# A change to a kernel

A Trainium2 kernel in Tile for eight cores. Each change is traced through the code before it is run; then its result is given, and at the end why.

## The inputs

From the reference program:

~~~python
kernel_name = 'mk_adj_preln_d4_adj_r2_9d6167'
~~~

The reference program's inputs, by name, type and shape, before any split over the cores:

~~~text
x: bfloat16 [4096, 128]
adj: bfloat16 [4096, 4096]
L0_gnn_t: bfloat16 [1]
L0_gnn_alpha: bfloat16 [1]
L0_gnn_W: bfloat16 [128, 128]
L0_gnn_b: bfloat16 [128]
L1_gnn_ff0_w: bfloat16 [2, 128, 128]
L1_gnn_ff1_w: bfloat16 [2, 128, 128]
L1_gnn_attn_w: bfloat16 [2, 256]
L1_gnn_g1: bfloat16 [128]
L1_gnn_b1: bfloat16 [128]
L1_gnn_g2: bfloat16 [128]
L1_gnn_b2: bfloat16 [128]
L2_gnn_cmt_weight: bfloat16 [4096]
L2_gnn_W: bfloat16 [128, 128]
L2_gnn_a: bfloat16 [256]
~~~

## The kernel

This version passes the check below. Lines that stand in the diff are not repeated here, as marked.

~~~python
from concourse import mybir
import concourse.bass as bass
BF = mybir.dt.bfloat16
F32 = mybir.dt.float32
ALU = mybir.AluOpType
# ... lines 6 to 32 stand in the diff
        aw = sb.tile([128, 2, 2], BF, name="aw")
# ... lines 34 to 86 stand in the diff
            T.transpose(p[:], ff0[:, k, :], ident[:])
            S.copy(R[:, 0:128], p[:])
# ... lines 89 to 326 stand in the diff
~~~

## The check

Each version is built for the chip and then run in the instruction-level simulator with its race detector on. The run must end, and the outputs must be finite and agree with the reference within bounds. A version can fail by a data race, a semaphore race, a deadlock, NaN or inf, wrong values, a read of memory that it has not written, or a refusal by the build. The simulator fills memory that was never written with NaN and refuses most reads of bytes that still belong to an earlier tile. Tile gives a tile its slot at its first write; tiles of one tag take their slots in the order in which the code first writes them, while other ready work may be reordered; a deadlock over slots is found when the kernel is built.

## Change 1, to the kernel above

~~~diff
--- before.py
+++ after.py
@@ -6,27 +6,45 @@
 ACT = mybir.ActivationFunctionType
 GROUPS = [list(range(8))]
 PW = 132
+BIG = 1e30
+SYNC = mybir.DependencyInfo(mybir.DependencyClass.Sync, mybir.DependencyReason.DATA)
 def input_shard_spec():
-    return {}
+    return {"x": (("core_a", "core_b", "hbm"), None)}
 def kernel(tc, ins, outs):
     nc = tc.nc
     V, S, G, T = nc.vector, nc.scalar, nc.gpsimd, nc.tensor
     adj, x = ins["adj"], ins["x"]
-    pid = nc.sync.partition_id()
     with tc.sbuf_pool(name="sb", bufs=1) as sb, tc.sbuf_pool(name="wk", bufs=2) as wk, \
-            tc.psum_pool(name="pacc", bufs=1) as pacc, tc.psum_pool(name="pm", bufs=2) as pm:
+            tc.psum_pool(name="pacc", bufs=1) as pacc, tc.psum_pool(name="pm", bufs=4) as pm:
+        def bank(dt=F32, n=512):
+            return pm.tile([128, n], dt, name="bank")
+        def acc4():
+            return pacc.tile([128, 4, 512], F32, name="acc4")
         x_own = sb.tile([128, 4, 128], BF, name="x_own")
-        nc.sync.dma_start(out=x_own[:], in_=x[bass.ds(pid * 512, 512), :].rearrange("(p q) f -> p q f", q=4))
+        nc.scalar.dma_start(out=x_own[:], in_=x[:, :].rearrange("(p q) f -> p q f", q=4))
+        w0 = sb.tile([128, 128], BF, name="w0")
+        nc.scalar.dma_start(out=w0[:], in_=ins["L0_gnn_W"][:, :])
+        pid = nc.sync.partition_id()
         A = sb.tile([128, 4, 4096], BF, name="A", tag="A")
         arow = adj[bass.ds(pid * 512, 512), :].rearrange("(p q) c -> p q c", q=4)
-        for c in range(4):
-            nc.sync.dma_start(out=A[:, :, c * 1024:(c + 1) * 1024], in_=arow[:, :, c * 1024:(c + 1) * 1024])
+        a_dma = [nc.sync.dma_start(out=A[:, :, c * 512:(c + 1) * 512], in_=arow[:, :, c * 512:(c + 1) * 512]) for c in range(8)]
         ccol = adj[:, bass.ds(pid * 512, 512)].rearrange("(r p q) c -> r p q c", r=8, q=4)
+        bb = sb.tile([128, 128], BF, name="bb")
+        nc.scalar.dma_start(out=bb[:], in_=ins["L0_gnn_b"][:].unsqueeze(0).broadcast_to((128, 128)))
+        al = sb.tile([128, 1], BF, name="al")
+        nc.scalar.dma_start(out=al[:], in_=ins["L0_gnn_alpha"][:].unsqueeze(0).broadcast_to((128, 1)))
+        ident = sb.tile([128, 128], BF, name="ident")
+        V.memset(ident[:], 0.0)
+        G.affine_select(out=ident[:], in_=ident[:], pattern=[[-1, 128]], compare_op=ALU.not_equal, fill=1.0, base=0, channel_multiplier=1)
+        cst = sb.tile([128, 4], F32, name="cst")
+        V.memset(cst[:, 0:1], 1e-5)
+        V.memset(cst[:, 1:2], 1e-10)
+        V.memset(cst[:, 2:3], -1.0)
+        eps, eps2, m1 = cst[:, 0:1], cst[:, 1:2], cst[:, 2:3]
         def load_small(ap, shape, name):
             t = sb.tile(shape, BF, name=name)
-            nc.scalar.dma_start(out=t[:], in_=ap)
+            nc.gpsimd.dma_start(out=t[:], in_=ap)
             return t
-        w0 = load_small(ins["L0_gnn_W"][:, :], [128, 128], "w0")
         ff0 = load_small(ins["L1_gnn_ff0_w"][:, :, :].rearrange("k o f -> o k f"), [128, 2, 128], "ff0")
         ff1 = load_small(ins["L1_gnn_ff1_w"][:, :, :].rearrange("k o f -> o k f"), [128, 2, 128], "ff1")
         w2 = load_small(ins["L2_gnn_W"][:, :], [128, 128], "w2")
@@ -34,53 +52,125 @@
         a2 = sb.tile([128, 2], BF, name="a2")
         gb = sb.tile([128, 4], BF, name="gb")
         with nc.allow_non_contiguous_dma(reason="tiny vectors"):
-            nc.scalar.dma_start(out=aw[:], in_=ins["L1_gnn_attn_w"][:, :].rearrange("k (s c) -> c k s", s=2))
-            nc.scalar.dma_start(out=a2[:], in_=ins["L2_gnn_a"][:].rearrange("(s c) -> c s", s=2))
+            nc.gpsimd.dma_start(out=aw[:], in_=ins["L1_gnn_attn_w"][:, :].rearrange("k (s c) -> c k s", s=2))
+            nc.gpsimd.dma_start(out=a2[:], in_=ins["L2_gnn_a"][:].rearrange("(s c) -> c s", s=2))
             for i, n in enumerate(["g1", "b1", "g2", "b2"]):
-                nc.scalar.dma_start(out=gb[:, i:i + 1], in_=ins["L1_gnn_" + n][:].unsqueeze(1))
-        b0row = sb.tile([1, 128], BF, name="b0row")
-        nc.scalar.dma_start(out=b0row[:], in_=ins["L0_gnn_b"][:].unsqueeze(0))
-        al = sb.tile([128, 1], BF, name="al")
-        nc.scalar.dma_start(out=al[:], in_=ins["L0_gnn_alpha"][:].unsqueeze(0).broadcast_to((128, 1)))
-        ident = sb.tile([128, 128], BF, name="ident")
-        V.memset(ident[:], 0.0)
-        G.affine_select(out=ident[:], in_=ident[:], pattern=[[-1, 128]], compare_op=ALU.not_equal, fill=1.0, base=0, channel_multiplier=1)
-        eps = sb.tile([128, 1], F32, name="eps")
-        V.memset(eps[:], 1e-5)
-        m1 = sb.tile([128, 1], F32, name="m1")
-        V.memset(m1[:], -1.0)
-        ones_row = sb.tile([1, 128], BF, name="ones_row")
-        V.memset(ones_row[:], 1.0)
-        al32 = sb.tile([128, 1], F32, name="al32")
-        V.tensor_copy(al32[:], al[:])
-        al1 = sb.tile([128, 1], F32, name="al1")
-        V.tensor_scalar(out=al1[:], in0=al32[:], scalar1=-1.0, scalar2=1.0, op0=ALU.mult, op1=ALU.add)
-        def bank(dt=F32, n=512):
-            return pm.tile([128, n], dt, name="bank")
-        def acc4():
-            return pacc.tile([128, 4, 512], F32, name="acc4")
-        def two():
-            return pacc.tile([128, 4, 256], F32, name="two")
+                nc.gpsimd.dma_start(out=gb[:, i:i + 1], in_=ins["L1_gnn_" + n][:].unsqueeze(1))
+        def bc(t):
+            return t.unsqueeze(2).broadcast_to((128, 4, 128))
+        def stats(src, mv, q):
+            st = wk.tile([128, 6], F32, name="st", bufs=4)
+            V.bn_stats(st[:], src)
+            V.bn_aggr(mv[:, q, :], st[:])
+        def send(ev, pay):
+            with tc.collective(replica_groups=GROUPS, shared_outs=[ev[:]], sems=1) as cc:
+                inc = cc.remote_dma_broadcast_einops(ev[:], pay, remote_sem=cc.sems[0], repeat="R p f -> S p R f")
+                cc.wait_inc(cc.sems[0], inc, acquire=[ev[:]])
+        def evset(name, w=PW, n=4):
+            return [sb.tile([128, 8, w], BF, name=f"{name}{i}", tag=f"ev{w}_{i}", bufs=2 if w == PW else 1) for i in range(n)]
+        def rsqrt(mvv, name, bias):
+            sd = wk.tile([128, 4], F32, name="sd")
+            S.activation(out=sd[:], in_=mvv, func=ACT.Sqrt, bias=bias, scale=1.0)
+            rs = sb.tile([128, 4], F32, name=name)
+            V.reciprocal(rs[:], sd[:])
+            return rs
+        p = bank(BF, 128)
+        T.transpose(p[:], w0[:], ident[:])
+        w0T = sb.tile([128, 128], BF, name="w0T")
+        S.copy(w0T[:], p[:])
+        al2 = sb.tile([128, 2], F32, name="al2")
+        V.tensor_copy(al2[:, 0:1], al[:])
+        V.tensor_scalar(out=al2[:, 1:2], in0=al2[:, 0:1], scalar1=-1.0, scalar2=1.0, op0=ALU.mult, op1=ALU.add)
+        ab = sb.tile([128, 2, 128], F32, name="ab")
+        V.tensor_scalar(out=ab[:, 0, :], in0=bb[:], scalar1=al2[:, 0:1], scalar2=None, op0=ALU.mult)
+        al1e = sb.tile([128, 1], F32, name="al1e")
+        V.tensor_scalar(out=al1e[:], in0=al2[:, 1:2], scalar1=1e-30, scalar2=None, op0=ALU.add)
+        V.tensor_scalar(out=ab[:, 1, :], in0=bb[:], scalar1=al1e[:], scalar2=None, op0=ALU.mult)
+        mv0 = sb.tile([128, 4, 2], F32, name="mv0")
+        g0 = sb.tile([128, 4, 128], BF, name="g0")
+        for q in range(4):
+            stats(x_own[:, q, :], mv0, q)
+            V.tensor_scalar(out=g0[:, q, :], in0=x_own[:, q, :], scalar1=mv0[:, q, 0:1], scalar2=0.0, op0=ALU.subtract, op1=ALU.max)
+        rs0 = rsqrt(mv0[:, :, 1], "rs0", eps)
+        ra = sb.tile([128, 2, 4], F32, name="ra")
+        V.tensor_scalar(out=ra[:, 0, :], in0=rs0[:], scalar1=al2[:, 0:1], scalar2=None, op0=ALU.mult)
+        V.tensor_scalar(out=ra[:, 1, :], in0=rs0[:], scalar1=al2[:, 1:2], scalar2=None, op0=ALU.mult)
+        pay0 = sb.tile([128, 4, PW], BF, name="pay0")
+        own0 = sb.tile([128, 4, PW], BF, name="own0")
+        V.tensor_copy(pay0[:, :, 128:129], al2[:, 0:1].unsqueeze(1).broadcast_to((128, 4, 1)))
+        V.tensor_copy(own0[:, :, 128:129], al1e[:].unsqueeze(1).broadcast_to((128, 4, 1)))
+        V.memset(pay0[:, :, 129:132], 0.0)
+        ev0 = evset("ev0")
+        pt = bank(BF, 512)
+        pv0 = bank()
+        for q in range(4):
+            T.transpose(pt[:, q * 128:(q + 1) * 128], g0[:, q, :], ident[:])
+        gT0 = sb.tile([128, 512], BF, name="gT0")
+        V.tensor_copy(gT0[:, 0:256], pt[:, 0:256])
+        S.copy(gT0[:, 256:512], pt[:, 256:512])
+        for q in range(4):
+            T.matmul(pv0[:, q * 128:(q + 1) * 128], gT0[:, q * 128:(q + 1) * 128], w0T[:], start=True, stop=True)
+        last = None
+        for q in range(4):
+            last = V.scalar_tensor_tensor(out=pay0[:, q, 0:128], in0=pv0[:, q * 128:(q + 1) * 128], scalar=ra[:, 0, q:q + 1], in1=ab[:, 0, :], op0=ALU.mult, op1=ALU.add)
+            send(ev0[q], pay0[:, q, :])
+            if q == 1:
+                for c in range(2, 8):
+                    tc.add_manual_dep(a_dma[c].ins, last.ins.name, SYNC, reason="broadcast first")
+        for q in range(4):
+            V.scalar_tensor_tensor(out=own0[:, q, 0:128], in0=pv0[:, q * 128:(q + 1) * 128], scalar=ra[:, 1, q:q + 1], in1=ab[:, 1, :], op0=ALU.mult, op1=ALU.add)
+        adjT = sb.tile([128, 32, 512], BF, name="adjT", tag="adjT")
+        maskT = sb.tile([128, 32, 512], BF, name="maskT")
+        Av = A[:].rearrange("i q (r p s) -> i q r s p", r=8, s=4)
+        o0 = acc4()
+        def l0_mm(r, qs, ss, first, stop):
+            for q in qs:
+                for s in ss:
+                    T.matmul(o0[:, q, 0:129], adjT[:, s * 8 + r, q * 128:(q + 1) * 128], ev0[s][:, r, 0:129], start=False, stop=stop and s == 3)
+        def l0_tr(r):
+            for s in range(4):
+                pb = bank(BF, 512)
+                for q in range(4):
+                    T.transpose(pb[:, q * 128:(q + 1) * 128], Av[:, q, r, s, :], ident[:])
+                if s % 2 == 0:
+                    V.tensor_copy(adjT[:, s * 8 + r, :], pb[:])
+                else:
+                    S.copy(adjT[:, s * 8 + r, :], pb[:])
+        LAG = 2
+        for r in range(8):
+            l0_tr(r)
+            if r == LAG:
+                for q in range(4):
+                    T.matmul(o0[:, q, 0:129], ident[:], own0[:, q, 0:129], start=True, stop=False)
+            if r >= LAG:
+                l0_mm(r - LAG, range(4), range(4), False, False)
+        for r in range(8 - LAG, 8):
+            l0_mm(r, range(4), range(4), False, r == 7)
         def tr(in_, name):
             p = bank(BF, 128)
             T.transpose(p[:], in_, ident[:])
             t = sb.tile([128, 128], BF, name=name)
             S.copy(t[:], p[:])
             return t
-        w0T = tr(w0[:], "w0T")
-        b0row4 = sb.tile([1, 4, 128], BF, name="b0row4")
-        V.tensor_copy(b0row4[:], b0row[:].unsqueeze(1).broadcast_to((1, 4, 128)))
         g32 = sb.tile([128, 4], F32, name="g32")
         V.tensor_copy(g32[:], gb[:])
         Lg = sb.tile([128, 128], BF, name="Lg")
-        V.memset(Lg[:], 0.0)
-        V.tensor_scalar(out=Lg[:], in0=ident[:], scalar1=g32[:, 0:1], scalar2=None, op0=ALU.mult)
-        row127 = sb.tile([128, 128], BF, name="row127")
-        V.tensor_scalar(out=row127[:], in0=ident[:, 127:128].broadcast_to((128, 128)), scalar1=g32[:, 0:1], scalar2=None, op0=ALU.mult)
-        V.tensor_sub(Lg[:], Lg[:], row127[:])
+        Lc = sb.tile([128, 128], BF, name="Lc")
+        tmpw = wk.tile([128, 128], F32, name="tmpw", bufs=1)
+        V.tensor_sub(tmpw[:], ident[:], ident[:, 127:128].broadcast_to((128, 128)))
+        V.tensor_scalar(out=Lg[:], in0=tmpw[:], scalar1=g32[:, 0:1], scalar2=None, op0=ALU.mult)
         V.tensor_copy(Lg[:, 127:128], gb[:, 1:2])
-        Wp, wsrep, ff1g, brow = [], [], [], []
-        wd = sb.tile([128, 2], BF, name="wd")
+        V.tensor_scalar(out=tmpw[:], in0=ident[:], scalar1=-1.0 / 128, scalar2=None, op0=ALU.add)
+        V.tensor_scalar(out=Lc[:], in0=tmpw[:], scalar1=g32[:, 0:1], scalar2=None, op0=ALU.mult)
+        C2 = sb.tile([128, 128], BF, name="C2")
+        V.tensor_copy(C2[:], tmpw[:])
+        b1rep = sb.tile([128, 128], BF, name="b1rep")
+        V.tensor_copy(b1rep[:], gb[:, 1:2].broadcast_to((128, 128)))
+        b2rep = sb.tile([128, 128], BF, name="b2rep")
+        V.tensor_copy(b2rep[:], gb[:, 3:4].broadcast_to((128, 128)))
+        Wp, ff1c, br1 = [], [], []
+        wc = sb.tile([128, 4], BF, name="wc")
+        gbias = sb.tile([128, 2], F32, name="gbias")
         for k in range(2):
             R = sb.tile([128, 130], BF, name=f"R{k}")
             p = bank(BF, 128)
@@ -89,238 +179,281 @@
             p = bank(F32, 2)
             T.matmul(p[:], ff0[:, k, :], aw[:, k, :], start=True, stop=True)
             V.tensor_copy(R[:, 128:130], p[:])
-            p = bank(F32, 130)
-            T.matmul(p[:], Lg[:], R[:], start=True, stop=True)
+            p = bank(F32, 128)
+            T.matmul(p[:], Lg[:], R[:, 0:128], start=True, stop=True)
             W = sb.tile([128, 129], BF, name=f"Wp{k}")
-            V.tensor_copy(W[:, 0:128], p[:, 0:128])
+            S.copy(W[:, 0:128], p[:])
             V.tensor_copy(W[:, 128:129], ident[:, 127:128])
             Wp.append(W)
-            ws = sb.tile([128, 128], BF, name=f"wsrep{k}")
-            V.tensor_copy(ws[:], p[:, 128:129].broadcast_to((128, 128)))
-            wsrep.append(ws)
-            V.tensor_copy(wd[:, k:k + 1], p[:, 129:130])
+            p = bank(F32, 4)
+            T.matmul(p[:, 0:2], Lc[:], R[:, 128:130], start=True, stop=True)
+            V.tensor_copy(wc[:, k:4:2], p[:, 1::-1] if False else p[:, 0:2])
+            p = bank(F32, 4)
+            T.matmul(p[:, 0:2], b1rep[:], R[:, 128:130], start=True, stop=True)
+            cs2 = wk.tile([128, 2], F32, name="cs2")
+            V.tensor_copy(cs2[:], p[:, 0:2])
+            V.tensor_tensor(out=gbias[:, k:k + 1], in0=cs2[:, 0:1], in1=cs2[:, 1:2], op=ALU.add)
             fT = tr(ff1[:, k, :], f"ff1T{k}")
-            f1 = sb.tile([128, 128], BF, name=f"ff1g{k}")
-            V.tensor_scalar(out=f1[:], in0=fT[:], scalar1=g32[:, 2:3], scalar2=None, op0=ALU.mult)
-            ff1g.append(f1)
+            fg = wk.tile([128, 128], BF, name="fg")
+            V.tensor_scalar(out=fg[:], in0=fT[:], scalar1=g32[:, 2:3], scalar2=None, op0=ALU.mult)
             p = bank(F32, 128)
-            T.matmul(p[0:1, :], gb[:, 3:4], fT[:], start=True, stop=True)
-            br = sb.tile([1, 4, 128], BF, name=f"brow{k}")
-            V.tensor_scalar(out=br[:], in0=p[0:1, :].unsqueeze(1).broadcast_to((1, 4, 128)), scalar1=1.0, scalar2=None, op0=ALU.add)
-            brow.append(br)
+            T.matmul(p[:], C2[:], fg[:], start=True, stop=True)
+            fc = sb.tile([128, 128], BF, name=f"ff1c{k}")
+            S.copy(fc[:], p[:])
+            ff1c.append(fc)
+            p = bank(F32, 128)
+            T.matmul(p[:], b2rep[:], fT[:], start=True, stop=True)
+            br = sb.tile([128, 128], F32, name=f"br{k}")
+            V.tensor_scalar(out=br[:], in0=p[:], scalar1=1.0, scalar2=None, op0=ALU.add)
+            br1.append(br)
+        V.tensor_scalar(out=gbias[:], in0=gbias[:], scalar1=-0.99, scalar2=None, op0=ALU.mult)
         w2T = tr(w2[:], "w2T")
-        W2 = sb.tile([128, 129], BF, name="W2")
+        W2 = sb.tile([128, 130], BF, name="W2")
         V.tensor_copy(W2[:, 0:128], w2[:])
         p = bank(F32, 2)
         T.matmul(p[:], w2T[:], a2[:], start=True, stop=True)
-        V.tensor_copy(W2[:, 128:129], p[:, 1:2])
-        ws2 = sb.tile([128, 128], BF, name="ws2")
-        V.tensor_copy(ws2[:], p[:, 0:1].broadcast_to((128, 128)))
-        def bc(t):
-            return t.unsqueeze(2).broadcast_to((128, 4, 128))
-        def ln(src, out, relu):
-            st = wk.tile([128, 4, 6], F32, name="st")
-            mv = wk.tile([128, 4, 2], F32, name="mv")
-            sd = wk.tile([128, 4], F32, name="sd")
-            rs = wk.tile([128, 4], F32, name="rs")
-            for q in range(4):
-                V.bn_stats(st[:, q, :], src[:, q, :])
-            for q in range(4):
-                V.bn_aggr(mv[:, q, :], st[:, q, :])
-            S.activation(out=sd[:], in_=mv[:, :, 1], func=ACT.Sqrt, bias=eps[:], scale=1.0)
-            V.reciprocal(rs[:], sd[:])
-            for q in range(4):
-                V.tensor_scalar(out=out[:, q, :], in0=src[:, q, :], scalar1=mv[:, q, 0:1], scalar2=rs[:, q:q + 1], op0=ALU.subtract, op1=ALU.mult)
-            if relu:
-                V.tensor_scalar(out=out, in0=out, scalar1=0.0, scalar2=None, op0=ALU.max)
-        def transpose4(src, name):
-            p = bank(BF, 512)
-            for q in range(4):
-                T.transpose(p[:, q * 128:(q + 1) * 128], src[:, q, :], ident[:])
-            t = sb.tile([128, 512], BF, name=name)
-            V.tensor_copy(t[:, 0:256], p[:, 0:256])
-            S.copy(t[:, 256:512], p[:, 256:512])
-            return t
-        def exchange(pays):
-            evs = [sb.tile([128, 8, 4 * pays[0].shape[2]], BF, name=f"ev{exchange.n}_{i}", tag="ev", bufs=3) for i in range(len(pays))]
-            exchange.n += 1
-            for ev, pay in zip(evs, pays):
-                with tc.collective(replica_groups=GROUPS, shared_outs=[ev[:]], sems=1) as cc:
-                    inc = cc.remote_dma_broadcast_einops(ev[:], pay[:].rearrange("p q f -> p (q f)"), remote_sem=cc.sems[0], repeat="R p f -> S p R f")
-                    cc.wait_inc(cc.sems[0], inc, acquire=[ev[:]])
-            return evs
-        exchange.n = 0
-        def recip_guard(src, n):
-            z = wk.tile([128, 4], F32, name="rg_z")
-            d = wk.tile([128, 4], F32, name="rg_d")
-            V.tensor_scalar(out=z[:], in0=src, scalar1=0.0, scalar2=None, op0=ALU.is_equal)
-            V.tensor_tensor(out=d[:], in0=src, in1=z[:], op=ALU.add)
-            V.reciprocal(d[:], d[:])
-            o = sb.tile([128, 4], F32, name=n)
-            V.tensor_tensor(out=o[:], in0=d[:], in1=z[:], op=ALU.subtract)
-            return o
-        pay0 = sb.tile([128, 4, PW], BF, name="pay0")
-        V.memset(pay0[:], 1.0)
-        ln(x_own[:], pay0[:, :, 0:128], True)
-        h0b = sb.tile([128, 4, 128], F32, name="h0b")
-        V.tensor_scalar(out=h0b[:], in0=pay0[:, :, 0:128], scalar1=al1[:], scalar2=None, op0=ALU.mult)
-        (ev0,) = exchange([pay0])
-        adjT = sb.tile([128, 32, 512], BF, name="adjT")
-        maskT = sb.tile([128, 32, 512], BF, name="maskT")
-        Av = A[:].rearrange("i q (r p s) -> i q r s p", r=8, s=4)
-        for r in range(8):
-            for s2 in range(2):
-                p = bank(BF, 1024)
-                for ds in range(2):
-                    for q in range(4):
-                        T.transpose(p[:, (ds * 4 + q) * 128:(ds * 4 + q + 1) * 128], Av[:, q, r, s2 * 2 + ds, :], ident[:])
-                dst = adjT[:, 4 * r + 2 * s2:4 * r + 2 * s2 + 2, :].rearrange("p a b -> p (a b)")
-                if s2 == 0:
-                    V.tensor_copy(dst, p[:])
-                else:
-                    S.copy(dst, p[:])
-            V.tensor_scalar(out=maskT[:, 4 * r:4 * r + 4, :], in0=adjT[:, 4 * r:4 * r + 4, :], scalar1=0.0, scalar2=None, op0=ALU.is_gt)
-        o0 = acc4()
-        for t in range(32):
-            for q in range(4):
-                T.matmul(o0[:, q, 0:129], adjT[:, t, q * 128:(q + 1) * 128], ev0[:, t // 4, (t % 4) * PW:(t % 4) * PW + 129], start=t == 0, stop=t == 31)
+        V.tensor_copy(W2[:, 128:130], p[:])
+        for s in range(4):
+            V.tensor_scalar(out=maskT[:, s * 8:s * 8 + 8, :], in0=adjT[:, s * 8:s * 8 + 8, :], scalar1=0.0, scalar2=None, op0=ALU.is_gt)
         vpid = nc.vector.partition_id()
         msave = sb.tile([128, 4, 512], BF, name="msave")
-        eye4 = wk.tile([128, 4, 512], BF, name="eye4", tag="Tt")
+        eye4 = wk.tile([128, 4, 512], BF, name="eye4", bufs=1)
         V.memset(eye4[:], 0.0)
         for q in range(4):
             V.tensor_copy(eye4[:, q, q * 128:(q + 1) * 128], ident[:])
-        V.tensor_copy(msave[:], maskT[:, bass.ds(vpid * 4, 4), :])
-        V.tensor_tensor(out=maskT[:, bass.ds(vpid * 4, 4), :], in0=msave[:], in1=eye4[:], op=ALU.max)
-        deg = wk.tile([128, 4], F32, name="deg")
-        V.tensor_scalar(out=deg[:], in0=o0[:, :, 128], scalar1=al32[:], scalar2=al1[:], op0=ALU.mult, op1=ALU.add)
-        dinv = recip_guard(deg[:], "dinv")
-        u32 = wk.tile([128, 4, 128], F32, name="u32", tag="fa")
-        V.scalar_tensor_tensor(out=u32[:], in0=o0[:, :, 0:128], scalar=al32[:], in1=h0b[:], op0=ALU.mult, op1=ALU.add)
-        u = wk.tile([128, 4, 128], BF, name="u", tag="ba")
-        V.tensor_tensor(out=u[:], in0=u32[:], in1=bc(dinv[:]), op=ALU.mult)
-        uT = transpose4(u[:], "uT")
-        y = bank()
-        for q in range(4):
-            T.matmul(y[:, q * 128:(q + 1) * 128], uT[:, q * 128:(q + 1) * 128], w0T[:], start=q == 0, stop=False, skip_group_check=True)
-        T.matmul(y[:], ones_row[:], b0row4[:].rearrange("p a b -> p (a b)"), start=False, stop=True, skip_group_check=True)
+        mview = maskT[:].rearrange("p (s r) i -> p s r i", s=4)
+        mown = mview[:, :, bass.ds(vpid, 1), :]
+        V.tensor_copy(msave[:].unsqueeze(2), mown)
+        V.tensor_tensor(out=mown, in0=msave[:].unsqueeze(2), in1=eye4[:].unsqueeze(2), op=ALU.max)
+        dinv = sb.tile([128, 4], F32, name="dinv")
         x1 = sb.tile([128, 4, 128], F32, name="x1")
-        V.scalar_tensor_tensor(out=x1[:], in0=y[:].rearrange("p (q f) -> p q f", q=4), scalar=0.0, in1=x_own[:], op0=ALU.max, op1=ALU.add)
-        h1 = sb.tile([128, 4, 128], BF, name="h1")
-        ln(x1[:], h1[:], True)
-        xt = sb.tile([128, 4, 128], BF, name="xt")
-        ln(h1[:], xt[:], False)
-        V.memset(xt[:, :, 127:128], 1.0)
-        xT = transpose4(xt[:], "xT")
-        pd = bank(F32, 8)
-        for q in range(4):
-            T.matmul(pd[:, 2 * q:2 * q + 2], xT[:, q * 128:(q + 1) * 128], wd[:], start=True, stop=True)
-        pdv = pd[:].rearrange("p (q k) -> p q k", k=2)
+        mv1 = sb.tile([128, 4, 2], F32, name="mv1")
+        mv1g = sb.tile([128, 4, 2], F32, name="mv1g")
+        g1 = sb.tile([128, 4, 128], BF, name="g1")
+        gT1 = sb.tile([128, 512], BF, name="gT1")
+        pt = bank(BF, 512)
+        pd = bank(F32, 16)
+        V.reciprocal(dinv[:], o0[:, :, 128])
+        for q in range(4):
+            t2 = wk.tile([128, 128], F32, name="t2")
+            S.activation(out=t2[:], in_=o0[:, q, 0:128], func=ACT.Relu, scale=dinv[:, q:q + 1])
+            V.tensor_tensor(out=x1[:, q, :], in0=t2[:], in1=x_own[:, q, :], op=ALU.add)
+            stats(x1[:, q, :], mv1, q)
+            V.tensor_scalar(out=g1[:, q, :], in0=x1[:, q, :], scalar1=mv1[:, q, 0:1], scalar2=0.0, op0=ALU.subtract, op1=ALU.max)
+            T.transpose(pt[:, q * 128:(q + 1) * 128], g1[:, q, :], ident[:])
+            S.copy(gT1[:, q * 128:(q + 1) * 128], pt[:, q * 128:(q + 1) * 128])
+            T.matmul(pd[:, 4 * q:4 * q + 4], gT1[:, q * 128:(q + 1) * 128], wc[:], start=True, stop=True)
+            stats(g1[:, q, :], mv1g, q)
+        wv = wk.tile([128, 4], F32, name="wv")
+        V.scalar_tensor_tensor(out=wv[:], in0=mv1[:, :, 1], scalar=1e-5, in1=mv1g[:, :, 1], op0=ALU.mult, op1=ALU.add)
+        r2 = rsqrt(wv[:], "r2", eps2)
+        ds = sb.tile([128, 4, 4], F32, name="ds")
+        V.tensor_tensor(out=ds[:], in0=pd[:].rearrange("p (q n) -> p q n", n=4), in1=r2[:].unsqueeze(2).broadcast_to((128, 4, 4)), op=ALU.mult)
+        pay1 = [sb.tile([128, 4, PW], BF, name=f"pay1_{k}") for k in range(2)]
         Fp = sb.tile([128, 4, 2], F32, name="Fp")
-        S.activation(out=Fp[:], in_=pdv, func=ACT.Exp, scale=0.01)
-        pays = []
-        for k in range(2):
-            pay = sb.tile([128, 4, PW], BF, name=f"pay1_{k}")
-            V.memset(pay[:], 0.0)
-            S.activation(out=pay[:, :, 128:129], in_=pdv[:, :, k:k + 1], func=ACT.Exp, scale=0.99)
-            V.tensor_tensor(out=pay[:, :, 0:128], in0=xt[:], in1=bc(Fp[:, :, k]), op=ALU.mult)
-            pays.append(pay)
+        S.activation(out=Fp[:], in_=ds[:, :, 2:4], func=ACT.Exp, scale=0.01)
+        rF = sb.tile([128, 4, 2], F32, name="rF")
+        V.tensor_tensor(out=rF[:], in0=Fp[:], in1=r2[:].unsqueeze(2).broadcast_to((128, 4, 2)), op=ALU.mult)
+        for k in range(2):
+            G.memset(pay1[k][:, :, 129:132], 0.0)
+            S.activation(out=pay1[k][:, :, 127:128], in_=Fp[:, :, k:k + 1], func=ACT.Copy)
+            S.activation(out=pay1[k][:, :, 128:129], in_=ds[:, :, 2 + k:3 + k], func=ACT.Exp, scale=0.99)
+        ev1 = [evset("ev1a"), evset("ev1b")]
+        Gc = sb.tile([128, 2, 4], BF, name="Gc")
+        for k in range(2):
+            S.activation(out=Gc[:, k, :], in_=ds[:, :, k], func=ACT.Exp, scale=-0.99, bias=gbias[:, k:k + 1])
+        for k in range(2):
+            for q in range(4):
+                V.tensor_scalar(out=pay1[k][:, q, 0:127], in0=g1[:, q, 0:127], scalar1=mv1g[:, q, 0:1], scalar2=rF[:, q, k:k + 1], op0=ALU.subtract, op1=ALU.mult)
+                send(ev1[k][q], pay1[k][:, q, :])
         Gk = []
         for k in range(2):
             ps = bank()
-            T.matmul(ps[:], wsrep[k][:], xT[:], start=True, stop=True)
+            for q in range(4):
+                T.matmul(ps[:, q * 128:(q + 1) * 128], Gc[:, k, q:q + 1].broadcast_to((128, 128)), ident[:], start=True, stop=True)
             g = sb.tile([128, 512], BF, name=f"G{k}")
-            S.activation(out=g[:], in_=ps[:], func=ACT.Exp, scale=-0.99)
+            S.copy(g[:], ps[:])
             Gk.append(g)
-        ev1 = exchange(pays)
         C = sb.tile([128, 32, 512], BF, name="C", tag="A")
         for r in range(8):
             nc.sync.dma_start(out=C[:, 4 * r:4 * r + 4, :], in_=ccol[r])
+        rs1 = rsqrt(mv1[:, :, 1], "rs1", eps)
+        h1 = sb.tile([128, 4, 128], BF, name="h1")
         x1m = sb.tile([128, 4, 128], F32, name="x1m")
+        for q in range(4):
+            G.tensor_scalar(out=h1[:, q, :], in0=g1[:, q, :], scalar1=rs1[:, q:q + 1], scalar2=1.0, op0=ALU.mult, op1=ALU.mult)
         G.tensor_scalar(out=x1m[:], in0=x1[:], scalar1=1.0, scalar2=-1.0, op0=ALU.mult, op1=ALU.add)
-        def weights(g, ev, col, r, pool_tt):
-            Tt = wk.tile([128, 4, 512], BF, name="Tt")
-            for q in range(4):
-                V.tensor_scalar(out=Tt[:, q, :], in0=g[:], scalar1=ev[:, r, q * PW + col:q * PW + col + 1], scalar2=None, op0=ALU.max)
-            Pt = wk.tile([128, 4, 512], BF, name="Pt", bufs=3)
-            (G if pool_tt else V).tensor_tensor(out=Pt[:], in0=Tt[:], in1=maskT[:, 4 * r:4 * r + 4, :], op=ALU.mult)
+        RELU, POOL, DVE = "relu", "pool", "dve"
+        def produce(kind, g, ev, col, s, h):
+            n = produce.n % 8
+            produce.n += 1
+            Tt = Pt = TP[:, 4 * n:4 * n + 4, :]
+            for j in range(4):
+                c = ev[s][:, 4 * h + j, col:col + 1]
+                if kind == RELU:
+                    S.activation(out=Tt[:, j, :], in_=g[:], func=ACT.Relu, scale=-1.0, bias=c)
+                elif kind == POOL:
+                    G.tensor_scalar(out=Tt[:, j, :], in0=g[:], scalar1=BIG, scalar2=c, op0=ALU.min, op1=ALU.max)
+                else:
+                    V.tensor_scalar(out=Tt[:, j, :], in0=g[:], scalar1=c, scalar2=None, op0=ALU.max)
+            V.tensor_tensor(out=Pt, in0=Tt, in1=maskT[:, s * 8 + 4 * h:s * 8 + 4 * h + 4, :], op=ALU.mult)
             return Pt
+        produce.n = 0
+        TP = sb.tile([128, 32, 512], BF, name="TP", tag="adjT")
+        KINDS = [DVE, RELU, POOL, RELU, POOL, DVE, RELU, POOL]
+        ORDER = [0, 1, 2, 3, 5, 4, 6, 7]
         o1 = acc4()
         xacc = x1m
-        for k in range(2):
-            for r in range(8):
-                Pt = weights(Gk[k], ev1[k], 128, r, r in (2, 5))
-                for q in range(4):
-                    T.matmul(o1[:, k, :], ev1[k][:, r, q * PW:q * PW + 128], Pt[:, q, :], start=(r == 0 and q == 0), stop=(r == 7 and q == 3))
+        mv2 = sb.tile([128, 4, 2], F32, name="mv2")
+        g2 = sb.tile([128, 4, 128], BF, name="g2")
+        for k in range(2):
+            ev = ev1[k]
+            Ps = {}
+            relus = [i for i in range(8) if KINDS[i] == RELU]
+            for n, i in enumerate(relus):
+                for j in range(4):
+                    t = (i // 2) * 8 + 4 * (i % 2) + j
+                    T.matmul(o1[:, 2 + k, :], ev[i // 2][:, 4 * (i % 2) + j, 0:128], maskT[:, t, :], start=n == 0 and j == 0, stop=n == len(relus) - 1 and j == 3)
+            for i in range(8):
+                Ps[i] = produce(KINDS[i], Gk[k], ev, 128, i // 2, i % 2)
+            for n, i in enumerate(ORDER):
+                for j in range(4):
+                    T.matmul(o1[:, k, :], ev[i // 2][:, 4 * (i % 2) + j, 0:128], Ps[i][:, j, :], start=n == 0 and j == 0, stop=n == 7 and j == 3)
+            GM = wk.tile([128, 512], F32, name="GM", bufs=1)
+            V.tensor_tensor(out=GM[:], in0=o1[:, 2 + k, :], in1=Gk[k][:], op=ALU.mult)
             ob = wk.tile([128, 512], BF, name="ob")
-            S.copy(ob[:], o1[:, k, :])
-            pp = two()
-            for q in range(4):
-                T.matmul(pp[:, q, 0:129], ob[:, q * 128:(q + 1) * 128], Wp[k][:], start=True, stop=True)
+            pp = [bank(F32, 258) for _ in range(2)]
+            mva = sb.tile([128, 4, 2], F32, name=f"mva{k}")
             rz = wk.tile([128, 4], F32, name="rz")
-            V.reciprocal(rz[:], pp[:, :, 128])
-            att = wk.tile([128, 4, 128], F32, name="att", tag="fa")
-            V.tensor_tensor(out=att[:], in0=pp[:, :, 0:128], in1=bc(rz[:]), op=ALU.mult)
-            V.tensor_tensor(out=att[:], in0=att[:], in1=h1[:], op=ALU.add)
-            an = wk.tile([128, 4, 128], BF, name="an", tag="ba")
-            ln(att[:], an[:], False)
-            anT = transpose4(an[:], f"anT{k}")
+            att = wk.tile([128, 4, 128], BF, name="att")
+            pt = bank(BF, 512)
+            aT = wk.tile([128, 512], BF, name="aT")
             pf = bank()
             for q in range(4):
-                T.matmul(pf[:, q * 128:(q + 1) * 128], anT[:, q * 128:(q + 1) * 128], ff1g[k][:], start=q == 0, stop=False, skip_group_check=True)
-            T.matmul(pf[:], ones_row[:], brow[k][:].rearrange("p a b -> p (a b)"), start=False, stop=True, skip_group_check=True)
-            e = wk.tile([128, 512], F32, name="e")
-            S.activation(out=e[:], in_=pf[:], func=ACT.Exp, bias=m1[:], scale=1.0)
-            E = wk.tile([128, 512], F32, name="E")
-            V.scalar_tensor_tensor(out=E[:], in0=e[:], scalar=1.0, in1=pf[:], op0=ALU.min, op1=ALU.max)
+                sl = slice(q * 128, (q + 1) * 128)
+                V.tensor_tensor(out=ob[:, sl], in0=o1[:, k, sl], in1=GM[:, sl], op=ALU.add)
+                pq = pp[q // 2][:, (q % 2) * 129:(q % 2) * 129 + 129]
+                T.matmul(pq, ob[:, sl], Wp[k][:], start=True, stop=True)
+                V.reciprocal(rz[:, q:q + 1], pq[:, 128:129])
+                V.scalar_tensor_tensor(out=att[:, q, :], in0=pq[:, 0:128], scalar=rz[:, q:q + 1], in1=h1[:, q, :], op0=ALU.mult, op1=ALU.add)
+                T.transpose(pt[:, sl], att[:, q, :], ident[:])
+                S.copy(aT[:, sl], pt[:, sl])
+                T.matmul(pf[:, sl], aT[:, sl], ff1c[k][:], start=True, stop=True)
+                stats(att[:, q, :], mva, q)
+            ra1 = rsqrt(mva[:, :, 1], f"ra1_{k}", eps)
             xn = sb.tile([128, 4, 128], F32, name=f"xn{k}")
-            V.scalar_tensor_tensor(out=xn[:], in0=E[:].rearrange("p (q f) -> p q f", q=4), scalar=0.5, in1=xacc[:], op0=ALU.mult, op1=ALU.add)
+            for q in range(4):
+                sl = slice(q * 128, (q + 1) * 128)
+                yy = wk.tile([128, 128], F32, name="yy")
+                V.scalar_tensor_tensor(out=yy[:], in0=pf[:, sl], scalar=ra1[:, q:q + 1], in1=br1[k][:], op0=ALU.mult, op1=ALU.add)
+                e = wk.tile([128, 128], F32, name="e")
+                S.activation(out=e[:], in_=yy[:], func=ACT.Exp, bias=m1, scale=1.0)
+                E = wk.tile([128, 128], F32, name="E")
+                V.scalar_tensor_tensor(out=E[:], in0=e[:], scalar=1.0, in1=yy[:], op0=ALU.min, op1=ALU.max)
+                V.scalar_tensor_tensor(out=xn[:, q, :], in0=E[:], scalar=0.5, in1=xacc[:, q, :], op0=ALU.mult, op1=ALU.add)
             xacc = xn
         x2 = xacc
-        V.tensor_copy(maskT[:, bass.ds(vpid * 4, 4), :], msave[:])
-        h2 = sb.tile([128, 4, 128], BF, name="h2")
-        ln(x2[:], h2[:], True)
-        hT = transpose4(h2[:], "hT")
-        pv = two()
-        for q in range(4):
-            T.matmul(pv[:, q, 0:129], hT[:, q * 128:(q + 1) * 128], W2[:], start=True, stop=True)
+        V.tensor_copy(mown, msave[:].unsqueeze(2))
+        pt = bank(BF, 512)
+        gT2 = sb.tile([128, 512], BF, name="gT2")
+        pv = [bank(F32, 260) for _ in range(2)]
+        for q in range(4):
+            sl = slice(q * 128, (q + 1) * 128)
+            stats(x2[:, q, :], mv2, q)
+            V.tensor_scalar(out=g2[:, q, :], in0=x2[:, q, :], scalar1=mv2[:, q, 0:1], scalar2=0.0, op0=ALU.subtract, op1=ALU.max)
+            T.transpose(pt[:, sl], g2[:, q, :], ident[:])
+            S.copy(gT2[:, sl], pt[:, sl])
+            T.matmul(pv[q // 2][:, (q % 2) * 130:(q % 2) * 130 + 130], gT2[:, sl], W2[:], start=True, stop=True)
+        rs2 = rsqrt(mv2[:, :, 1], "rs2", eps)
+        ds2 = sb.tile([128, 4, 2], F32, name="ds2")
+        for hq in range(2):
+            V.tensor_tensor(out=ds2[:, 2 * hq:2 * hq + 2, :], in0=pv[hq][:].rearrange("p (q n) -> p q n", n=130)[:, :, 128:130],
+                            in1=rs2[:, 2 * hq:2 * hq + 2].unsqueeze(2).broadcast_to((128, 2, 2)), op=ALU.mult)
         pay2 = sb.tile([128, 4, PW], BF, name="pay2")
-        V.memset(pay2[:], 0.0)
+        G.memset(pay2[:, :, 130:132], 0.0)
         Fp2 = sb.tile([128, 4], F32, name="Fp2")
-        S.activation(out=Fp2[:], in_=pv[:, :, 128], func=ACT.Exp, scale=0.2)
-        S.activation(out=pay2[:, :, 129:130], in_=pv[:, :, 128:129], func=ACT.Exp, scale=0.8)
-        V.tensor_copy(pay2[:, :, 128:129], Fp2[:].unsqueeze(2))
-        V.tensor_tensor(out=pay2[:, :, 0:128], in0=pv[:, :, 0:128], in1=bc(Fp2[:]), op=ALU.mult)
+        S.activation(out=Fp2[:], in_=ds2[:, :, 1], func=ACT.Exp, scale=0.2)
+        rF2 = sb.tile([128, 4], F32, name="rF2")
+        V.tensor_tensor(out=rF2[:], in0=Fp2[:], in1=rs2[:], op=ALU.mult)
+        S.activation(out=pay2[:, :, 128:129], in_=Fp2[:].unsqueeze(2), func=ACT.Copy)
+        S.activation(out=pay2[:, :, 129:130], in_=ds2[:, :, 1:2], func=ACT.Exp, scale=0.8)
+        Gc2 = sb.tile([128, 4], BF, name="Gc2")
+        Gc2f = sb.tile([128, 4], F32, name="Gc2f")
+        S.activation(out=Gc2f[:], in_=ds2[:, :, 0], func=ACT.Exp, scale=-0.8)
+        V.tensor_copy(Gc2[:], Gc2f[:])
+        V.tensor_copy(Gc2f[:], Gc2[:])
+        ev2 = evset("ev2")
+        for q in range(4):
+            V.tensor_scalar(out=pay2[:, q, 0:128], in0=pv[q // 2][:, (q % 2) * 130:(q % 2) * 130 + 128], scalar1=rF2[:, q:q + 1], scalar2=None, op0=ALU.mult)
+            send(ev2[q], pay2[:, q, :])
         ps = bank()
-        T.matmul(ps[:], ws2[:], hT[:], start=True, stop=True)
+        for q in range(4):
+            T.matmul(ps[:, q * 128:(q + 1) * 128], Gc2[:, q:q + 1].broadcast_to((128, 128)), ident[:], start=True, stop=True)
         G2 = sb.tile([128, 512], BF, name="G2")
-        S.activation(out=G2[:], in_=ps[:], func=ACT.Exp, scale=-0.8)
-        (ev2,) = exchange([pay2])
+        S.copy(G2[:], ps[:])
         o2 = acc4()
-        for r in range(8):
-            Pt = weights(G2, ev2, 129, r, r in (2, 5))
-            for t in range(4):
+        relus = [i for i in range(8) if KINDS[i] == RELU]
+        KINDS2 = KINDS
+        for q in range(4):
+            T.matmul(o2[:, q, 0:258], ident[:], maskT[:, 0, 0:258], start=True, stop=False, skip_group_check=True) if False else None
+        seq = []
+        for n, i in enumerate(relus):
+            for j in range(4):
+                seq.append(("M", i, j))
+        Ps = {}
+        for i in range(8):
+            Ps[i] = produce(KINDS2[i], G2, ev2, 129, i // 2, i % 2)
+        for i in ORDER:
+            for j in range(4):
+                seq.append(("P", i, j))
+        for n, (kind, i, j) in enumerate(seq):
+            t = (i // 2) * 8 + 4 * (i % 2) + j
+            for q in range(4):
+                if kind == "M":
+                    lhs, o = maskT[:, t, q * 128:(q + 1) * 128], 256
+                else:
+                    lhs, o = Ps[i][:, j, q * 128:(q + 1) * 128], 0
+                T.matmul(o2[:, q, o:o + 129], lhs, ev2[i // 2][:, 4 * (i % 2) + j, 0:129], start=n == 0, stop=n == len(seq) - 1, skip_group_check=True)
+        x3 = sb.tile([128, 4, 128], F32, name="x3")
+        mv3 = sb.tile([128, 4, 2], F32, name="mv3")
+        g3 = sb.tile([128, 4, 128], BF, name="g3")
+        for q in range(4):
+            GM2 = wk.tile([128, 129], F32, name="GM2")
+            S.activation(out=GM2[:], in_=o2[:, q, 256:385], func=ACT.Copy, scale=Gc2f[:, q:q + 1])
+            oo = wk.tile([128, 129], F32, name="oo")
+            V.tensor_tensor(out=oo[:], in0=o2[:, q, 0:129], in1=GM2[:], op=ALU.add)
+            rz2 = wk.tile([128, 1], F32, name="rz2")
+            V.reciprocal(rz2[:], oo[:, 128:129])
+            rl = wk.tile([128, 128], F32, name="rl")
+            V.tensor_scalar(out=rl[:], in0=oo[:, 0:128], scalar1=rz2[:], scalar2=0.0, op0=ALU.mult, op1=ALU.max)
+            V.tensor_tensor(out=x3[:, q, :], in0=rl[:], in1=x2[:, q, :], op=ALU.add)
+            stats(x3[:, q, :], mv3, q)
+            V.tensor_scalar(out=g3[:, q, :], in0=x3[:, q, :], scalar1=mv3[:, q, 0:1], scalar2=0.0, op0=ALU.subtract, op1=ALU.max)
+        rs3 = rsqrt(mv3[:, :, 1], "rs3", eps)
+        pay3 = sb.tile([128, 4, PW], BF, name="pay3")
+        G.memset(pay3[:], 1.0)
+        ev3 = evset("ev3")
+        for q in range(4):
+            V.tensor_scalar(out=pay3[:, q, 0:128], in0=g3[:, q, :], scalar1=rs3[:, q:q + 1], scalar2=None, op0=ALU.mult)
+            send(ev3[q], pay3[:, q, :])
+        o3 = acc4()
+        Cv = C[:].rearrange("p (r s) (c q) -> p r s q c", r=8, q=4)
+        for s in range(4):
+            for r in range(8):
                 for q in range(4):
-                    T.matmul(o2[:, q, 0:129], Pt[:, t, q * 128:(q + 1) * 128], ev2[:, r, t * PW:t * PW + 129], start=(r == 0 and t == 0), stop=(r == 7 and t == 3))
-        rz2 = wk.tile([128, 4], F32, name="rz2")
-        V.reciprocal(rz2[:], o2[:, :, 128])
-        x3 = sb.tile([128, 4, 128], F32, name="x3")
-        V.scalar_tensor_tensor(out=x3[:], in0=o2[:, :, 0:128], scalar=0.0, in1=bc(rz2[:]), op0=ALU.max, op1=ALU.mult)
-        V.tensor_tensor(out=x3[:], in0=x3[:], in1=x2[:], op=ALU.add)
-        pay3 = sb.tile([128, 4, PW], BF, name="pay3")
-        V.memset(pay3[:], 1.0)
-        ln(x3[:], pay3[:, :, 0:128], True)
-        (ev3,) = exchange([pay3])
-        o3 = acc4()
-        Cv = C[:].rearrange("p t (c q) -> p t q c", q=4)
-        for t in range(32):
-            for q in range(4):
-                T.matmul(o3[:, q, 0:129], Cv[:, t, q, :], ev3[:, t // 4, (t % 4) * PW:(t % 4) * PW + 129], start=t == 0, stop=t == 31)
-        ci = recip_guard(o3[:, :, 128], "ci")
-        x4 = wk.tile([128, 4, 128], F32, name="x4", tag="fa")
-        V.tensor_tensor(out=x4[:], in0=o3[:, :, 0:128], in1=bc(ci[:]), op=ALU.mult)
+                    T.matmul(o3[:, q, 0:129], Cv[:, r, s, q, :], ev3[s][:, r, 0:129], start=s == 0 and r == 0, stop=s == 3 and r == 7)
+        z = wk.tile([128, 4], F32, name="z")
+        V.tensor_scalar(out=z[:], in0=o3[:, :, 128], scalar1=0.0, scalar2=None, op0=ALU.is_equal)
+        d = wk.tile([128, 4], F32, name="d")
+        V.tensor_tensor(out=d[:], in0=o3[:, :, 128], in1=z[:], op=ALU.add)
+        V.reciprocal(d[:], d[:])
+        ci = wk.tile([128, 4], F32, name="ci")
+        V.tensor_tensor(out=ci[:], in0=d[:], in1=z[:], op=ALU.subtract)
         pay4 = sb.tile([128, 4, 128], BF, name="pay4")
-        V.tensor_tensor(out=pay4[:], in0=x4[:], in1=x3[:], op=ALU.add)
-        (ev4,) = exchange([pay4])
-        nc.sync.dma_start(out=outs[0].rearrange("(r p q) f -> p r q f", r=8, q=4),
-                          in_=ev4[:].rearrange("p r (q f) -> p r q f", q=4))
+        ev4 = evset("ev4", 256, 2)
+        oview = outs[0].rearrange("(r p h q) f -> h p r (q f)", r=8, h=2, q=2)
+        for h in range(2):
+            for q in (2 * h, 2 * h + 1):
+                V.scalar_tensor_tensor(out=pay4[:, q, :], in0=o3[:, q, 0:128], scalar=ci[:, q:q + 1], in1=x3[:, q, :], op0=ALU.mult, op1=ALU.add)
+            send(ev4[h], pay4[:, 2 * h:2 * h + 2, :].rearrange("p q f -> p (q f)"))
+            nc.sync.dma_start(out=oview[h], in_=ev4[h][:])
~~~

### Trace

1. Hunks in order.
 - Header: `BIG`, `SYNC`; `input_shard_spec` now shards `x`.
 - Pools: `pm` goes from 2 to 4 bufs, `two()` is dropped, `acc4` stays in `pacc`. `x_own` is read from the whole local `x`. `A` loads in 8 chunks of 512 columns. Small loads move to the gpsimd queue.
 - Layer 0: W is applied before aggregation, with `pay0`, `own0`, four sends, `adjT` re-indexed to `s * 8 + r`, and `o0` in 4 banks.
 - Setup: `Lc`, `C2`, `b1rep`, `b2rep`, `wc`, `gbias`, `ff1c`, `br1`.
 - Layer 1: `Gc`, `produce` into `TP` (tag adjT), mask matmuls into `o1[:, 2 + k, :]`.
 - Layer 2: both sums in one bank of `o2`. Layer 3 and output: `ev3`, two halves of `ev4`.

2. PSUM space: `acc4` is 4×512 fp32 = 4 banks with bufs 1; `bank` has 4 slots of one bank. 4+4 = 8, exactly the number the Trainium skill's PSUM page gives per partition.

3. Can the four `bank` slots deadlock? In the layer 1 tail the live ones are `pp[0]`, `pt`, `pf`, and `pp[1]`, first written at q=2: four. Nothing else asks for a bank until the `pf` reads in `yy`. Before it, the two `ps` tiles are freed by `S.copy(g[:], ps[:])`. For k=1, `pp[0]` needs a slot whose k=0 readers all sit earlier in the code. Next come `pt`, `pv[0]`, `pv[1]`, `ps`, four again, all fed by earlier work. Closed.

4. Is the `x` sharding consistent? `x[:, :]` as `(p q) f` with q=4 fills 128 partitions if the local shard has 512 rows, the count the old `bass.ds(pid * 512, 512)` took. The mapping of mesh axes to core number is not printed, so nothing here contradicts it.

5. Forward edge: `tc.add_manual_dep(a_dma[c].ins, last.ins.name, SYNC, ...)` ties chunks 2 to 7 to the q=1 write of `pay0`. Can it form a cycle? That write reads `pv0`, `ra`, `ab`, which come from `x_own`, `w0`, `bb`, `al`, all loaded on the scalar queue. None reads `A`. Read in either direction the edge makes no cycle.

6. Layer 0 accumulation. At r=2 the code issues `T.matmul(o0[:, q, 0:129], ident[:], own0...start=True)` and then `l0_mm(0)` with start=False. Each q has its own bank, so one start clears it once. r=0..5 run inside the loop, r=6 and 7 after it; the stop falls at r=7, s=3. `adjT[:, s * 8 + r]` pairs with `ev0[s][:, r]`, which holds `pay0[:, s]` of core r. Indices agree.

7. Layer 0 algebra: the sum holds A·al·(hW+b) + (1-al)(hW+b), and column 128 holds the degree, so dividing gives u·W+b. With degree 0, `al1e` leaves 1e-30·b over 1e-30 = b, as the old guard gave. `pay0` columns 0:128, 128 and 129:132 are all written before sending; `own0` is read only over 0:129.

8. `ev` slots: tag `ev132_i` has two bufs. `ev0` takes one, `ev1a` the other, and `ev1b` waits for the `ev0` readers, the layer 0 matmuls, all earlier. `ev2` follows `ev1a`'s readers, `ev3` follows `ev1b`'s. Could a peer overwrite a slot still being read? Each send names `shared_outs=[ev[:]]` on a collective, the mechanism under which the old `ev` tag, six tiles over three slots, was reused. The code offers no path around it.

9. Layer 1 scores: `wc[:, k:4:2]` gives columns 0,2 for k=0 and 1,3 for k=1, so `ds` 0:2 is source and 2:4 destination, as read. Bias moves into `gbias` = -0.99·(sum of both), used in `Gc`; the constant factor dropped from `Fp` cancels in the normalisation. The variance 1e-5·var1 + var_g + 1e-10 equals the nested norm's, since 1/rs1² is var1 + 1e-5. `pay1` 0:127, 127, 128 and 129:132 are all written.

10. `produce`: n runs 0 to 7 over `TP` blocks 4n..4n+3, up to 31, within 32. k=1 reuses block 0 after the k=0 matmuls, a hazard on tracked tile ranges. RELU gives max(g,c)-g; the missing g·mask comes from the mask matmuls over the same `relus` (1, 3, 6) times `Gk`. t for i=6, j=3 is 3·8+0+3 = 27, matching `ev[3][:, 3]`. `TP` takes `adjT`'s slot after the transposed matmuls and the `is_gt` reads.

11. Are the operands legal? `bias=c` is a bf16 [128,1] slice. The Trainium skill's activation-table page allows bias as a per-partition SBUF pointer, though it names no dtype for the pointer. `G.tensor_scalar` touches only SBUF. Vector ops with a PSUM input, such as `GM`, `ob`, `yy`, have just one.

12. Own mask block: `mview[:, :, bass.ds(vpid, 1), :]` is [128,4,1,512], matching `msave[:].unsqueeze(2)`; `eye4` sets block s on columns s·128.., the diagonal for node (p, s). The restore follows the k=1 reads in code.

13. Layer 2: `o2[:, q, 256:385]` and `0:129` share a bank. Does the second group lose data? start is only at n=0, an M matmul; the first P matmul has start=False on columns whose bits were cleared, so it overwrites, then adds. The Trainium skill's PSUM page lists this idiom for disjoint columns. `Gc2f` is re-read from the bf16 `Gc2`, so it matches `G2`. `pay2` 130:132 is zeroed, the rest written.

14. `pp` and `pv` put two closed start/stop groups in one bank on disjoint columns; the later start clears bits only, and no earlier group adds again. Layer 3: `Cv` as `(r s) (c q)` with `ev3[s][:, r]` matches the `ccol[r]` load. `oview[h]` is [128, 8, 256], as `ev4[h]`.

15. Weighing: no index, slot count or written range fails. The riskiest new access is the shared bank of `o2`, closed by `start=n == 0`. What stays uncertain is the bf16 bias operand and the axis order of the shard. The forecast is a pass.

Verdict before the run: it passes the check (chance of passing: 75 in 100).

### Result

The version passed the check.

## Why change 1 passed

A near version produced NaN or inf:

~~~text
concourse.bass_interp.WorkerFailure: Worker process crashed during simulation: 1 (exit code 1), 2 (exit code 1), 3 (exit code 1), 4 (exit code 1)
Worker 1 raised bass_rust.NonfiniteError: rz_931 has 11 nonfinite elements, 8.59375%
(The other workers' errors are in this exception's `raised`, and on stderr.)
~~~

From that version to this one:

~~~diff
--- before.py
+++ after.py
@@ -286,7 +286,7 @@
         RELU, POOL, DVE = "relu", "pool", "dve"
         def produce(kind, g, ev, col, s, h):
-            n = produce.n % 4
+            n = produce.n % 8
             produce.n += 1
-            Tt, Pt = TP[:, 4 * n:4 * n + 4, :], TP[:, 16 + 4 * n:20 + 4 * n, :]
+            Tt = Pt = TP[:, 4 * n:4 * n + 4, :]
             for j in range(4):
                 c = ev[s][:, 4 * h + j, col:col + 1]
~~~

The easiest place to break was the buffering in `produce`. All eight calls stand in the code before the first matmul that reads their results, so eight weight blocks must exist at once. `n = produce.n % 8` with `Tt = Pt = TP[:, 4 * n:4 * n + 4, :]` gives each its own block, 8 × 4 = 32, the whole of `TP`. The mask multiply works in place over identical ranges. Calls 8 to 15 (k=1) and 16 to 23 (layer 2) reuse blocks only after the earlier reading matmuls in code order, and Tile's dependency tracking holds them back.

The near version had `% 4`, with results only in slices 16 to 31 of `TP`, room for four. `Ps[4]` to `Ps[7]` were then written over `Ps[0]` to `Ps[3]` before any read. Tile orders conflicting accesses as the code writes them, so this is no race: the matmuls for `i` = 0 to 3 read the weights and mask of `i` = 4 to 7. A node with no masked neighbour in those chunks, and none in the mask sums of chunks 1 and 3, got denominator 0, so `V.reciprocal(rz[:, q:q + 1], pq[:, 128:129])` was not finite. The message names `rz`, 11 of 128 elements. The rule comes from the code and Tile's ordering.

The trace in hindsight. The forecast was right. Step 10 reached the deciding place: "n runs 0 to 7 over `TP` blocks" and block 0 is reused "after the k=0 matmuls". Both hold on recount. It did not say that eight results must be live together, nor test the in-place multiply, and step 15 named the shared bank of `o2` as the riskiest access instead.

Step 4 rests on a core order that is not printed, and step 8 leans partly on the old reuse of `ev`. The pass settles, for the simulator, the bf16 bias operand and the shard order, and, for the build, the four `bank` slots; it settles nothing about a run on the chip.

To carry over. When a loop produces all its blocks before a second loop consumes any, check that the modulus of the hand-made ring is at least the number of blocks live at once; within one tile, Tile orders the overwrite but does not keep the old data.
